# A change to a kernel

A Trainium2 kernel in raw Bass. Each change is traced through the code before it is run; then its result is given, and at the end why.

## The inputs

From the reference program:

~~~python
kernel_name = 'mk_macaron_d1_jaxref_r8_c119d0'
~~~

The reference program's inputs, by name, type and shape:

~~~text
L0_attn_hidden_states: float32 [4, 512, 256]
L0_attn_wq_a: float32 [256, 64]
L0_attn_q_a_norm_w: float32 [64]
L0_attn_wq_b: float32 [64, 2048]
L0_attn_wkv_a: float32 [256, 128]
L0_attn_kv_a_norm_w: float32 [64]
L0_attn_wkv_b: float32 [64, 2048]
L0_attn_wo: float32 [1024, 256]
L0_ffn_gate_kernel: float32 [256, 8]
L0_ffn_w0_kernel: float32 [8, 256, 512]
L0_ffn_w1_kernel: float32 [8, 256, 512]
L0_ffn_wo_kernel: float32 [8, 512, 256]
~~~

## The kernel

This version passes the check below. Parts that the changes do not touch are left out, as marked.

~~~python
import math
from contextlib import ExitStack
import numpy as np
import concourse.bass as bass
from concourse import mybir
F32 = mybir.dt.float32
F32R = mybir.dt.float32r
I32 = mybir.dt.int32
U32 = mybir.dt.uint32
ALU = mybir.AluOpType
ACT = mybir.ActivationFunctionType
AX = mybir.AxisListType
P = 128
B, S, D = 4, 512, 256
T = B * S
NT = T // P
GT = S // P
NG = NT // GT
KC = D // P
GROUPS = (((0, 2), (2, 2), (4, GT), (8, GT), (12, GT)), tuple((2 * g, 2) for g in range(NT // 2)))
GN = 2
E, TOPK, MLP = 8, 2, 512
MC = MLP // P
REGION = T + P
TILES = (T * TOPK + E * (P - 1)) // P
# ... lines 26 to 32 stand in the diff
HALF = ROPE // 2
PAIRS = NH // 2
SCALE = (HD + ROPE) ** -0.5
NPAIR = B * PAIRS
# ... lines 37 to 43 left out
def rope_tables():
    base, factor, fast, slow, orig, mscale = 10000.0, 40.0, 32.0, 1.0, 512, 0.707
    ex = np.arange(0, ROPE, 2, dtype=np.float64) / ROPE
# ... lines 47 to 51 left out
    ramp = np.clip((np.arange(HALF, dtype=np.float64) - low) / (high - low), 0.0, 1.0)
    freq = inter * ramp + extra * (1.0 - ramp)
    ang = np.outer(np.arange(S, dtype=np.float64), freq)
    m = (0.1 * mscale * math.log(factor) + 1.0) / 1.0
    return (np.cos(ang) * m).astype(np.float32), (np.sin(ang) * m).astype(np.float32)
C_ID, C_UP, C_ONE = 0, P, 2 * P
C_IOTA = 3 * P
C_BASE = C_IOTA + E
# ... lines 60 to 66 stand in the diff
C_ALL = C_SIN + S
def constants():
    c = np.zeros((P, C_ALL), np.float32)
    c[:, C_ID:C_ID + P] = np.eye(P)
    c[:, C_UP:C_UP + P] = np.triu(np.ones((P, P)), 1)
    c[:, C_ONE:C_ONE + P] = 1.0
    c[:, C_IOTA:C_IOTA + E] = np.arange(E)
    c[:, C_BASE:C_BASE + E] = np.arange(E) * REGION
# ... lines 75 to 80 stand in the diff
    c[:, C_COS:C_SIN] = np.tile(cos.T, (4, 1))
    c[:, C_SIN:C_ALL] = np.tile(sin.T, (4, 1))
    ids = (np.arange(NT)[None, :] * P + np.arange(P)[:, None]).astype(np.int32)
    return c, ids
class Steps:
    def __init__(self, eng, sem):
        self.eng, self.sem, self.done = eng, sem, 0
    def step(self, ins):
        ins.then_inc(self.sem, 1)
        self.done += 1
    def settle(self):
        self.eng.wait_ge(self.sem, self.done)
def build(nc, x_in, wq_a, qn_w, wq_rope, wq_in, wkv_a, kvn_w, wk_in, wv_in, wo, gate, w0, w1, wout, const, ids_in, out):
    xs = nc.dram_tensor("rows_by_expert", [E * REGION + SPARE * P, ROW], F32, kind="Internal").ap()
    xd = nc.dram_tensor("x_after_moe", [T, D], F32, kind="Internal").ap()
    invd = nc.dram_tensor("inverse_sums", [NPAIR, 2 * S], F32, kind="Internal").ap()
    atd = nc.dram_tensor("attended_transposed", [B * PAIRS * P, S], F32, kind="Internal").ap()
    ctx = ExitStack()
    with ctx:
        def sb(name, shape, dt=F32):
            return ctx.enter_context(nc.sbuf_tensor(name, shape, dt))
        def sem(name):
            return ctx.enter_context(nc.semaphore(name))
        def sems(name, n):
            return [sem(f"{name}{k}") for k in range(n)]
        bank = [ctx.enter_context(nc.psum_tensor(f"bank{k}", [P, 512], F32)) for k in range(8)]
        wraw = sb("expert_weights", [P, 2, WEXP])
        whi = sb("expert_weights_high", [P, 2 * WEXP], F32R)
        wlo_at = -(-nc.sbuf_base // 32) * 32
        wlo = sb("expert_weights_low", [P, 2 * WEXP], F32R)
        wlo_plain = nc.alloc_sbuf_tensor_at("expert_weights_low_plain", [P, 2 * WEXP], F32, offset=wlo_at)
        parts = sb("split_rows_and_inner", [P, 2 * (3 * D + MLP)], F32R)
        cst = sb("constants", [P, C_ALL])
        ids = sb("token_ids", [P, NT], I32)
        gate_sb = sb("gate_weights", [P, KC, E])
        wproj = sb("attention_in_weights", [P, KC, 3 * HD])
        norm_w = sb("latent_norm_weights", [P, 2])
        kvn_row = sb("latent_norm_row", [HD, HD])
        rows = [sb(f"rows{u}", [P, GT, TOPK, ROW]) for u in range(2)]
        wpair = sb("query_weights", [P, PAIRS, 3, P])
        rows.append(wpair[:, :, :, :].rearrange("p a s n -> p (a s n)")[:, 0:GT * TOPK * ROW]
                    .rearrange("p (t k n) -> p t k n", t=GT, k=TOPK))
# ... lines 123 to 129 stand in the diff
        used = [0]
        def tiny(shape, dt=F32):
# ... lines 132 to 138 stand in the diff
            return v.rearrange(f"p ({' '.join(names)}) -> p {' '.join(names)}", **dict(zip(names, shape)))
        def area(at, shape, parts=P):
            n = int(np.prod(shape))
            v = shared[0:parts, at:at + n]
            names = "abcd"[:len(shape)]
            return v.rearrange(f"p ({' '.join(names)}) -> p {' '.join(names)}", **dict(zip(names, shape)))
        def split_area(t, at, shape):
            n = int(np.prod(shape))
            names = "abcd"[:len(shape)]
            return t[:, at:at + n].rearrange(f"p ({' '.join(names)}) -> p {' '.join(names)}", **dict(zip(names, shape)))
        ident = cst[:, C_ID:C_ID + P]
        iota_e = cst[:, C_IOTA:C_IOTA + E]
        region_at = cst[:, C_BASE:C_BASE + E]
        minus_half = cst[:, C_HALF:C_HALF + NT]
        kcos = cst[:, C_KCOS:C_KSIN].rearrange("p (t c) -> p t c", t=GT)
        ksin = cst[:, C_KSIN:C_COS].rearrange("p (t c) -> p t c", t=GT)
        qcos, qsin = cst[:, C_COS:C_SIN], cst[:, C_SIN:C_ALL]
        stats = tiny([GT, 6])
        mv = tiny([NT, 2])
        veps = tiny([NT])
        rstd = tiny([NT])
# ... lines 160 to 162 left out
        topf = tiny([GT, TOPK])
# ... lines 164 to 174 left out
        slotf = tiny([TOPK, GT])
        slot = [[tiny([TOPK, n], U32) for _, n in GROUPS[0]], [tiny([TOPK, GN], U32) for _ in range(3)]]
        cnt = tiny([E])
        over = tiny([E, NT])
# ... lines 179 to 181 left out
        cnt_i = tiny([E], I32)
        texp = tiny([TILES])
        tfirst = tiny([TILES])
        trow = tiny([TILES])
        row_tab = tiny([TILES], I32)
        exp_tab = tiny([TILES], I32)
        fresh = tiny([TILES])
# ... lines 189 to 194 stand in the diff
        rrms = tiny([GT, 2])
        negmax = tiny([8])
        psum = [tiny([8]) for _ in range(2)]
# ... lines 198 to 208 stand in the diff
        xslot = [area(o + k * ROW, [ROW]) for k in range(3)]
        o += 3 * ROW + 2
        gated = area(o, [MLP])
        inter = area(o + MLP, [MLP])
        ysb = [area(o + 2 * MLP + k * D, [D]) for k in range(3)]
        kEh, kOh, cq = (split_area(whi, k * B * S, [B, S]) for k in range(3))
        kEl, kOl = (split_area(wlo, k * B * S, [B, S]) for k in range(2))
        prob = [area(k * S, [S]) for k in range(4)]
        ropeA, ropeB, rope = (area((4 + k) * S, [S]) for k in range(3))
        raw, inv, att = ([area((7 + 2 * n + k) * S, [S]) for k in range(2)] for n in range(3))
        invT = area(13 * S, [P], 8)
# ... lines 220 to 223 left out
        pT = area(F32_SHARED + o, [10, GT, P])
        o += PT_WORDS
        values = area(F32_SHARED + o, [B, GT, HD])
        o += B * GT * HD
        wch, wcl = ([split_area(split, o + (2 * k + par) * 3 * P, [3, P]) for par in range(2)] for k in range(2))
        xTh, xTl = (split_area(parts, k * 3 * D, [3, KC, P]) for k in range(2))
        interTh, interTl = (split_area(parts, 6 * D + k * MLP, [MC, P]) for k in range(2))
        late = wraw[:, :, :].rearrange("p a n -> p (a n)")
        xprep = [late[:, u * GT * D:(u + 1) * GT * D].rearrange("p (a n) -> p a n", a=GT) for u in range(2)]
        m = 2 * GT * D
# ... lines 234 to 241 left out
        attl = [late[:, 0:PAIRS * S].rearrange("p (a n) -> p a n", a=PAIRS), area(F32_SHARED, [PAIRS, S])]
        x2group = [wlo_plain[:, 2 * B * S + k * GT * D:2 * B * S + (k + 1) * GT * D].rearrange("p (a n) -> p a n", a=GT)
                   for k in range(2)]
        xTr = [wvo[:, 0:KC * S // D, :].rearrange("p a n -> p (a n)").rearrange("p (c n) -> p c n", c=KC),
               area(F32_SHARED + PAIRS * S, [KC, S])]
        const_in, x_in_sem = sem("const_in"), sems("x_group_in", NG)
        attw_in, xd_copied = sem("attw_in"), sem("xd_copied")
        zrow_ready = sem("zrow_ready")
        own_v, own_a, own_p = sem("own_v"), sem("own_a"), sem("own_p")
        veps_ready, rstd_ready = sems("veps_ready", 3), sems("rstd_ready", 3)
        xn_ready, xn_psum = sems("xn_ready", 3), sems("xn_psum", 3)
        xn_sb0, xn_sb1 = sems("xn_sb_a", 3), sems("xn_sb_b", 3)
        xn_copied = sems("xn_copied", 2)
        logits_psum, diff_ready, e2_ready = sems("logits_psum", 2), sems("diff_ready", 2), sems("e2_ready", 2)
# ... lines 256 to 262 stand in the diff
        outer_low_ready = sems("expert_outer_low", 2)
        xth_sb, ith_sb = sems("xt_high_sb", 2), sems("it_high_sb", 2)
        xt_psum, xt_sb = sems("xt_psum", 2), sems("xt_sb", 2)
# ... lines 266 to 270 left out
        pool_issue = sem("pool_issue")
        added = [sems(f"added{f}_", 3) for f in range(2)]
        scaled_w, fold_psum = sem("scaled_w"), sem("fold_psum")
        folded_w, folded_v, wa_ready = sem("folded_w"), sem("folded_v"), sem("wa_ready")
        proj_psum, proj_sb, var2_ready, rms_ready = sem("proj_psum"), sem("proj_sb"), sem("var2_ready"), sem("rms_ready")
        keys_ready, kT_psum = sem("keys_ready"), sem("kT_psum")
        k_high, k_low, v_kept = sem("keys_high"), sem("keys_low"), sem("values_kept")
        wc_high, wcur_ready = (sem(f"query_weights_{k}") for k in ("high", "ready"))
        qa_psum, qb_psum, qz_psum = sem("qa_psum"), sem("qb_psum"), sem("qz_psum")
        ropeA_sb, ropeB_sb, rope_ready = sem("ropeA_sb"), sem("ropeB_sb"), sem("rope_ready")
        qz_high, qz_low, rope_high, rope_low = sem("qz_high"), sem("qz_low"), sem("rope_high"), sem("rope_low")
        s_psum, max_ready, exp_ready = sem("s_psum"), sem("max_ready"), sem("exp_ready")
        pT_psum, pT_by_act, pT_by_dve = sem("pT_psum"), sem("pT_by_act"), sem("pT_by_dve")
        o_psum, raw_sb, squares_sb = sem("o_psum"), sem("raw_sb"), sem("squares_sb")
        pinv_ready, invT_psum, invT_sb, inv_stored = sem("pinv_ready"), sem("invT_psum"), sem("invT_sb"), sem("inv_stored")
        inv_in = sems("inv_in", 2)
        att_ready, att_stored = sem("att_ready"), sems("att_stored", 2)
        attl_in = sems("attl_in", 2)
        wo_psum, x2_ready, out_stored = sem("wo_psum"), sem("x2_ready"), sems("out_stored", 2)
# ... lines 290 to 299 left out
        def among(p, *these):
            return isinstance(p, int) and p in these
# ... lines 302 to 308 left out
        def query_bank(p, part):
            return bank[(7, 6, 3)[part]] if among(p, 0) else bank[7]
# ... lines 311 to 319 left out
        def is_last(i, k):
            return isinstance(i, int) and 3 * i + k == TILES - 1
        @block.sync
        def _(sp):
            first = x_in[0].rearrange("(t p) d -> p t d", p=P)
            sp.dma_start(cst[:, 0:C_KCOS], const[:, 0:C_KCOS]).then_inc(const_in, 16)
            sp.dma_start(xall[:, 0:GN, :], first[:, 0:GN, :]).then_inc(x_in_sem[0], 16)
            sp.dma_start(ids[:, :], ids_in).then_inc(const_in, 16)
            sp.dma_start(gate_sb[:, :, :], gate.rearrange("(c p) e -> p c e", p=P)).then_inc(const_in, 16)
            sp.dma_start(xall[:, GN:GT, :], first[:, GN:GT, :]).then_inc(x_rest_in, 16)
            for g in range(1, NG):
                sp.dma_start(xall[:, g * GT:(g + 1) * GT, :],
                             x_in[g].rearrange("(t p) d -> p t d", p=P)).then_inc(x_in_sem[g], 16)
            def load_tables():
                sp.dma_start(cst[:, C_KCOS:C_ALL], const[:, C_KCOS:C_ALL]).then_inc(const_in, 16)
                sp.dma_start(wproj[:, :, 0:2 * HD], wkv_a.rearrange("(c p) n -> p c n", p=P)).then_inc(attw_in, 16)
                sp.dma_start(wproj[:, :, 2 * HD:3 * HD], wq_a.rearrange("(c p) n -> p c n", p=P)).then_inc(attw_in, 16)
                for k in range(2):
                    rows_ = slice(k * HD, (k + 1) * HD)
                    sp.dma_start(norm_w[rows_, 0:1], qn_w.rearrange("(p a) -> p a", a=1)).then_inc(attw_in, 16)
                    sp.dma_start(norm_w[rows_, 1:2], kvn_w.rearrange("(p a) -> p a", a=1)).then_inc(attw_in, 16)
                sp.dma_start(kvn_row[:, :], kvn_w.rearrange("(a n) -> a n", a=1).to_broadcast([HD, HD])).then_inc(attw_in, 16)
            def load_head_weights():
                for k in range(2):
                    sp.dma_start(rope_w[k * HD:(k + 1) * HD].rearrange("p a h n -> p (a h n)"), wq_rope).then_inc(attw_in, 16)
                for to, w in ((qnT, wq_in), (knT, wk_in), (vT, wv_in)):
                    sp.dma_start(to.rearrange("p h n -> p (h n)"), w).then_inc(attw_in, 16)
            def load_output_weights():
                sp.dma_start(stage_o, wo.rearrange("(h v) n -> v h n", v=HD)).then_inc(attw_in, 16)
            def load_expert(f, e):
                to = wraw[:, bass.ds(e % 2, 1), :].rearrange("p a n -> p (a n)")
                for at, w, chunks, n in ((0, w0, KC, MLP), (KC * MLP, w1, KC, MLP), (2 * KC * MLP, wout, MC, D)):
                    sp.dma_start(to[:, at:at + chunks * n].rearrange("p (c n) -> p c n", c=chunks),
                                 w[bass.ds(e, 1)].rearrange("a (c p) n -> p (a c) n", p=P)).then_inc(w_in[f], 16)
# ... lines 354 to 370 stand in the diff
                        sp.wait_ge(scattered[1][u], 16 * GN * TOPK * ((NT // GN + 2 - u) // 3))
                sp.wait_ge(tables_ready[f], 2)
                def load_rows(t, v, again):
                    at = sp.value_load(row_tab[0:1, bass.ds(t, 1)], min_val=0, max_val=E * REGION + (SPARE - 1) * P)
                    if again:
                        sp.wait_ge(tag_sb[f], t - 2)
                    sp.dma_start(xslot[v], xs[bass.ds(at, P), :]).then_inc(slots_in[f][v], 16)
                load_rows(0, 0, False)
                load_rows(1, 1, False)
                sp.wait_ge(wlo_ready[f], 2)
# ... lines 381 to 383 left out
                def step(i, k):
                    t = i * 3 + k
                    if not isinstance(i, int) or t < TILES - 2:
# ... lines 387 to 398 stand in the diff
                        sp.wait_ge(outer_low_ready[f], e)
                        sp.wait_ge(w_in[f], e * 48 + 48)
                        load_expert(f, e + 1)
                expert_steps(sp, step)
                for v in range(3):
                    sp.wait_ge(added[f][v], 16 * TILES // 3)
            moe(0)
            def load_prep(g):
                if g > 1:
# ... lines 408 to 417 stand in the diff
            def spread(p, par):
                sp.wait_ge(invT_sb, p + 1)
                sp.dma_start(invd[p:p + 1, :].rearrange("a (k q) -> (a k) q", k=8), invT).then_inc(inv_stored, 16)
                sp.wait_ge(inv_stored, (p + 1) * 16)
                for hh in range(2):
                    sp.dma_start(inv[par][hh * HD:(hh + 1) * HD], invd[p:p + 1, hh * S:(hh + 1) * S].to_broadcast([HD, S])).then_inc(inv_in[par], 16)
# ... lines 424 to 428 left out
            spread(0, 0)
            spread(1, 1)
            load_prep(3)
# ... lines 432 to 440 stand in the diff
                    sp.wait_ge(xn_ready[2], (g - 1) * GT // GN)
                sp.dma_start(x2group[g % 2], xd[g * S:(g + 1) * S, :]
                             .rearrange("(t p) d -> p t d", p=P)).then_inc(x_in_sem[g % 2], 16)
# ... lines 444 to 453 left out
            for p in (NPAIR - 4, NPAIR - 3):
                store(p, p % 2)
                spread(p + 2, p % 2)
            sp.wait_ge(o_psum, NPAIR)
            load_attended(1)
            for p in (NPAIR - 2, NPAIR - 1):
                store(p, p % 2)
            for g in range(NG):
# ... lines 462 to 466 left out
                elif g + 2 == NG:
# ... lines 468 to 474 left out
        def _(pool):
            nc.gpsimd.memset(zrow[:, 0:D + 1], 0.0).then_inc(zrow_ready, 1)
            nc.gpsimd.memset(zrow[:, D + 1:ROW].bitcast(I32), SKIP).then_inc(zrow_ready, 1)
            def root(n, at, count):
                nc.gpsimd.tensor_tensor(rstd[:, bass.ds(at, count)], veps[:, bass.ds(at, count)],
                                        minus_half[:, 0:count], ALU.pow).then_inc(rstd_ready[n], 1)
            def scatter(f, g, ks=range(TOPK)):
                pool.wait_ge(slots_ready[f], g + 1)
                pool.wait_ge(xn_copied[f], g + 1)
                for k in ks:
                    for j in range(GROUPS[f][g][1]):
                        nc.gpsimd.indirect_dma_start(
                            out=xs, out_offset=bass.IndirectOffsetOnAxis(ap=group_slots(f, g)[:, k, j:j + 1], axis=0),
                            in_=group_rows(f, g)[:, j, k, :], in_offset=None).then_inc(scattered[f][0 if f == 0 else g % 3], 16)
            def add_results(f, dst):
                def outer_low(e):
                    par = e % 2
                    pool.wait_ge(whi_ready[f], e * 3 + 3)
                    nc.gpsimd.tensor_tensor(wlo[:, bass.ds(par * WEXP + 2 * WPIECE, WPIECE)],
                                            wraw[:, bass.ds(par, 1), 2 * WPIECE:3 * WPIECE].rearrange("p a n -> p (a n)"),
                                            whi[:, bass.ds(par * WEXP + 2 * WPIECE, WPIECE)].bitcast(F32),
                                            ALU.subtract).then_inc(outer_low_ready[f], 1)
                pool.wait_ge(tables_ready[f], 2)
                for t in range(TILES):
# ... lines 499 to 506 stand in the diff
                        out=dst, out_offset=bass.IndirectOffsetOnAxis(ap=tag[:, t, 1:2].bitcast(U32), axis=0),
                        in_=ysb[v], in_offset=None, bounds_check=T - 1, oob_is_err=False,
                        compute_op=ALU.add).then_inc(added[f][v], 16)
                    if t + 1 < TILES:
                        with pool.If(e > 0):
                            outer_low(e)
            pool.wait_ge(const_in, 48)
            for g, (t, n) in enumerate(GROUPS[0]):
                pool.wait_ge(veps_ready[0], g + 1)
                root(0, t, n)
                if g >= 2:
# ... lines 518 to 524 stand in the diff
                src = wpair[:, p % PAIRS, :, :]
                if p > 1:
                    pool.wait_ge(qz_psum, p - 1)
                nc.gpsimd.tensor_copy(wch[par], src).then_inc(wc_high, 1)
                pool.wait_ge(wc_high, p + 1)
                pool.sem_inc(pool_issue, 1)
                nc.gpsimd.tensor_tensor(wcl[par], src, wch[par].bitcast(F32), ALU.subtract).then_inc(wcur_ready, 1)
            def rope_sum(p):
                if not among(p, 0):
                    pool.wait_ge(rope_low, p * 2)
                pool.wait_ge(ropeB_sb, p + 1)
                nc.gpsimd.tensor_tensor(rope, ropeA, ropeB, ALU.add).then_inc(rope_ready, 1)
            def rope_lower(p, par):
                for hh in range(1 if among(p, 0) else 2):
# ... lines 539 to 545 left out
            def multiply(p, par):
# ... lines 547 to 550 left out
                nc.gpsimd.tensor_tensor(att[par], raw[par], inv[par], ALU.mult).then_inc(att_ready, 1)
# ... lines 552 to 563 left out
            def norm_tiles(g):
                pool.wait_ge(rstd_ready[1], g + 2)
                for j in range(GT):
                    x = xprep[g % 2][:, j, :]
                    ins = G.tensor_scalar(x, x, mv[:, j:j + 1, 0:1].rearrange("p a b -> p (a b)"),
                                          rstd[:, j:j + 1], ALU.subtract, ALU.mult)
                ins.then_inc(xn_ready[1], 1)
            def turn_keys(g):
                pool.wait_ge(proj_sb, g * 2 + 2)
                for n, (x, table) in enumerate(((HD, kcos), (HD + 1, ksin), (HD + 1, kcos), (HD, ksin))):
                    own.step(G.tensor_tensor(rt[n], proj[:, :, x:2 * HD:2], table, ALU.mult))
            def scale_keys(g):
                own.settle()
                pool.wait_ge(k_low, g * 3)
                for at in (0, 2 * HD):
                    G.tensor_tensor(keys[:, :, at:at + HALF], rt[0], rt[1], ALU.subtract)
                    G.tensor_tensor(keys[:, :, at + HALF:at + HD], rt[2], rt[3], ALU.add)
                pool.wait_ge(rms_ready, g + 1)
                for k in range(2):
                    G.tensor_tensor(cqn[:, :, k * HD:(k + 1) * HD], proj[:, :, 2 * HD:3 * HD],
                                    rrms[:, :, 1:2].to_broadcast([P, GT, HD]), ALU.mult)
                G.tensor_tensor(keys[:, :, HD:2 * HD], proj[:, :, 0:HD],
                                rrms[:, :, 0:1].to_broadcast([P, GT, HD]), ALU.mult).then_inc(keys_ready, 1)
            def keep_values(g):
                pool.wait_ge(keys_ready, g + 1)
                nc.gpsimd.tensor_copy(values[:, g, :, :], keys[:, :, HD:2 * HD]).then_inc(v_kept, 1)
            pool.wait_ge(const_in, 64)
            root_first(0)
            root_first(1)
            pool.wait_ge(folded_w, 2)
            pool.wait_ge(wa_ready, 1)
# ... lines 595 to 600 stand in the diff
            rope_lower(0, 0)
            load_weights(2, 0)
            def pair(p, par):
# ... lines 604 to 608 left out
                if p + 3 < NPAIR:
                    load_weights(p + 3, 1 - par)
                if p + 1 < NPAIR:
# ... lines 612 to 621 left out
                if p + 2 < NPAIR:
                    rope_sum(p + 2)
            for p in range(NPAIR):
                pair(p, p % 2)
            multiply(NPAIR - 2, 0)
            multiply(NPAIR - 1, 1)
# ... lines 628 to 634 stand in the diff
                    pool.wait_ge(veps_ready[2], g + 3)
                    root(2, 0, GN)
                scatter(1, g, (1,))
# ... lines 638 to 641 left out
        def _(act):
            own = Steps(act, own_a)
            def copy_rows(f, g):
                act.wait_ge(xn_ready[2 * f], g + 1)
                to = group_rows(f, g)
                nc.scalar.copy(to[:, :, 1, 0:D], to[:, :, 0, 0:D]).then_inc(xn_copied[f], 1)
# ... lines 648 to 665 left out
            act.wait_ge(tables_ready[0], 1)
            for e in range(E // 2, E):
                n = act.value_load(cnt_i[0:1, e:e + 1], min_val=0, max_val=T)
                nc.scalar.dma_start(xs[bass.ds(n + e * REGION, P), :], zrow[:, :]).then_inc(tails_zeroed[0], 16)
# ... lines 670 to 678 left out
            def moe(f):
                def xt_high(t, v):
                    act.wait_ge(xt_psum[f], t + 1)
                    nc.scalar.copy(xTh[:, v, :, :].rearrange("p c n -> p (c n)"), bank[0][:, 0:D]).then_inc(xth_sb[f], 1)
# ... lines 683 to 685 left out
                def step(i, k):
                    t = i * 3 + k
                    if is_first(i, k):
                        xt_high(0, 0)
                    else:
                        e = act.value_load(split_tab[0:1, bass.ds(t, 1)], min_val=0, max_val=E - 1)
                        it_high(t - 1)
                    act.wait_ge(h0_psum[f], t + 1)
                    nc.scalar.activation(gated, bank[4][:, :], ACT.Silu).then_inc(silu_ready[f], 1)
                    if not is_last(i, k):
                        xt_high(t + 1, (k + 1) % 3)
                    if not is_first(i, k):
                        with act.If(e > 0):
                            act.wait_ge(w_in[f], e * 48 + 48)
                            split_high(f, e, 0)
                            split_high(f, e, 1)
                            act.wait_ge(y_psum[f], t)
                            split_high(f, e, 2)
                act.wait_ge(tables_ready[f], 2)
                expert_steps(act, step)
                it_high(TILES - 1)
# ... lines 707 to 717 left out
                act.wait_ge(proj_sb, g * 2 + 2)
                nc.scalar.activation(psq[:, :, 0:3:2, :], proj.rearrange("p t (a n) -> p t a n", a=3)[:, :, 0:3:2, :],
                                     ACT.Square).then_inc(squares_sb, 1)
            def high_keys(g, n, b):
                act.wait_ge(kT_psum, g * 3 + n + 1)
                nc.scalar.copy((kEh, cq, kOh)[n][:, g, :], bank[b][:, :]).then_inc(k_high, 1)
            act.wait_ge(attw_in, 16 * 13)
            act.wait_ge(scaled_w, 1)
            for k in range(2):
                act.wait_ge(fold_psum, k + 1)
                src = bank[4 + k][:, :].rearrange("p (a h n) -> p a h n", a=4, h=2)
                for hh in range(2):
                    last = nc.scalar.activation(wpair[:, 4 * k:4 * k + 4, 2, (1 - hh) * HD:(2 - hh) * HD], src[:, :, hh, :],
                                                ACT.Copy, scale=norm_w[:, 0:1])
                last.then_inc(folded_w, 1)
            def value_weights(k, b):
                act.wait_ge(fold_psum, 2 + k + 1)
# ... lines 735 to 752 left out
            def copy_pT(p, par, k):
                act.wait_ge(pT_psum, p * 8 + k + 1)
                if k == 2 and not among(p, 0):
# ... lines 756 to 810 left out
            for p in range(NPAIR):
                pair(p, p % 2)
            take_inverse(NPAIR - 1)
            for g in range(NT // GN):
                last = g == NT // GN - 1
# ... lines 816 to 820 left out
                copy_rows(1, g)
                if last:
                    split_high(1, 0, 2)
# ... lines 824 to 829 stand in the diff
            own = Steps(dve, own_v)
            V = nc.vector
            def ln_stats(x, at, tiles, signal):
                for j in range(tiles):
                    own.step(V.bn_stats(stats[:, j, :], x[:, j, :]))
                own.settle()
                for j in range(tiles):
                    own.step(V.bn_aggr(mv[:, bass.ds(at + j, 1), :].rearrange("p a b -> p (a b)"), stats[:, j, :]))
                own.settle()
                ins = V.tensor_scalar(veps[:, bass.ds(at, tiles)],
                                      mv[:, bass.ds(at, tiles), 1:2].rearrange("p a b -> p (a b)"),
                                      LN_EPS, None, ALU.add)
# ... lines 842 to 845 left out
            def ln_rows(f, g, x, at):
                for j in range(GROUPS[f][g][1]):
                    ins = V.tensor_scalar(group_rows(f, g)[:, j, 0, 0:D], x[:, j, :],
                                          mv[:, bass.ds(at + j, 1), 0:1].rearrange("p a b -> p (a b)"),
                                          rstd[:, bass.ds(at + j, 1)], ALU.subtract, ALU.mult)
                ins.then_inc(xn_ready[2 * f], 1)
            def norm_rows(g, x):
                dve.wait_ge(scattered[1][g % 3], g // 3 * (16 * GN * TOPK))
# ... lines 854 to 858 left out
            def choose(f, g):
# ... lines 860 to 871 left out
                V.tensor_tensor(diff[:, 0:n].unsqueeze(2), top[:, 0:n, 1:2], top[:, 0:n, 0:1], ALU.subtract).then_inc(diff_ready[f], 1)
# ... lines 873 to 877 left out
                V.tensor_tensor(mask[:, 0:n], hot1[:, 0:n], hot2[:, 0:n], ALU.add).then_inc(mask_ready[f], 1)
# ... lines 879 to 890 left out
            def find_slots(f, g):
# ... lines 892 to 897 left out
                V.tensor_tensor(carry, carry.bitcast(F32), msum, ALU.add).then_inc(carry_ready[f], 1)
# ... lines 899 to 902 left out
                own.step(V.tensor_reduce(slotf[:, 1, 0:n], pl2[:, 0:n], AX.X, ALU.add))
                own.settle()
                V.tensor_copy(group_slots(f, g)[:, :, 0:n], slotf[:, :, 0:n]).then_inc(slots_ready[f], 1)
            def tables(f):
                dve.wait_ge(counts_psum[f], 1)
                own.step(V.tensor_copy(cnt, bank[3][:, 0:E]))
                own.settle()
                V.tensor_copy(cnt_i, cnt).then_inc(tables_ready[f], 1)
                own.step(V.tensor_tensor(over, cnt.unsqueeze(2).to_broadcast([P, E, NT]),
                                         cst[:, C_STEP:C_STEP + NT].unsqueeze(1).to_broadcast([P, E, NT]), ALU.is_gt))
                own.settle()
                own.step(V.tensor_reduce(ntile, over, AX.X, ALU.add))
                own.settle()
                own.step(V.tensor_scalar(ntile, ntile, 1.0, None, ALU.max))
                own.settle()
                own.step(V.tensor_tensor_scan(tend, ntile, zero8, 0.0, ALU.add, ALU.add))
                own.settle()
                own.step(V.tensor_tensor(ge_tab, cst[:, C_J:C_J + TILES].unsqueeze(2).to_broadcast([P, TILES, E]),
                                         tend.unsqueeze(1).to_broadcast([P, TILES, E]), ALU.is_ge))
                own.settle()
                own.step(V.tensor_reduce(texp, ge_tab, AX.X, ALU.add))
                own.settle()
                own.step(V.tensor_tensor(ge_tab, ge_tab, ntile.unsqueeze(1).to_broadcast([P, TILES, E]), ALU.mult))
                own.settle()
                own.step(V.tensor_reduce(tfirst, ge_tab, AX.X, ALU.add))
                own.settle()
                own.step(V.tensor_tensor(tfirst, cst[:, C_J:C_J + TILES], tfirst, ALU.subtract))
                own.step(V.tensor_scalar(trow, texp, float(REGION), None, ALU.mult))
                own.settle()
# ... lines 932 to 937 stand in the diff
                own.step(V.tensor_tensor(fresh[:, 1:TILES], texp[:, 1:TILES], texp[:, 0:TILES - 1], ALU.subtract))
                for ahead, tab in ((1, split_tab), (2, load_tab)):
                    own.settle()
                    own.step(V.tensor_scalar(event, texp, float(E - 1 - ahead), None, ALU.is_le))
                    own.settle()
                    own.step(V.tensor_tensor(event, event, fresh, ALU.mult))
                    own.step(V.tensor_scalar(trow, texp, 1.0, None, ALU.add))
                    own.settle()
                    ins = V.tensor_tensor(tab, trow, event, ALU.mult)
                    if ahead == 1:
                        own.step(ins)
                    else:
                        ins.then_inc(tables_ready[f], 1)
            def split_low(f, e, piece):
                par = e % 2
                dve.wait_ge(whi_ready[f], e * 3 + piece + 1)
                V.tensor_tensor(wlo[:, bass.ds(par * WEXP + piece * WPIECE, WPIECE)],
                                wraw[:, bass.ds(par, 1), piece * WPIECE:(piece + 1) * WPIECE].rearrange("p a n -> p (a n)"),
                                whi[:, bass.ds(par * WEXP + piece * WPIECE, WPIECE)].bitcast(F32),
                                ALU.subtract).then_inc((wlo_ready if piece < 2 else outer_low_ready)[f], 1)
            def moe(f):
                def xt_low(t, v):
                    dve.wait_ge(xth_sb[f], t + 1)
                    V.tensor_tensor(xTl[:, v, :, :].rearrange("p c n -> p (c n)"), bank[0][:, 0:D],
# ... lines 962 to 966 left out
                def multiply(t):
                    dve.wait_ge(h1_psum[f], t + 1)
                    dve.wait_ge(silu_ready[f], t + 1)
                    V.tensor_tensor(inter, gated, bank[5][:, :], ALU.mult).then_inc(inter_ready[f], 1)
                def keep_tag(t, k):
                    V.tensor_copy(tag[:, bass.ds(t, 1), :].rearrange("p a b -> p (a b)").bitcast(I32),
                                  xslot[k % 3][:, D:ROW].bitcast(I32)).then_inc(tag_sb[f], 1)
                def scale(t, i, v):
                    dve.wait_ge(y_psum[f], t + 1)
                    dve.wait_ge(tag_sb[f], t + 1)
                    if not isinstance(i, int) or i > 0:
                        dve.wait_ge(added[f][v], i * 16)
                    V.tensor_scalar(ysb[v], bank[7][:, 0:D], tag[:, bass.ds(t, 1), 0:1].rearrange("p a b -> p (a b)"),
                                    None, ALU.mult).then_inc(y_sb[f], 1)
# ... lines 981 to 986 left out
                def step(i, k):
                    t = i * 3 + k
                    if is_first(i, k):
                        xt_low(0, 0)
                    else:
                        e = dve.value_load(split_tab[0:1, bass.ds(t, 1)], min_val=0, max_val=E - 1)
                        it_low(t - 1)
                    if not is_last(i, k):
                        xt_low(t + 1, (k + 1) % 3)
                    multiply(t)
                    keep_tag(t, k)
                    if not is_first(i, k):
                        with dve.If(e > 0):
                            split_low(f, e, 0)
                        scale(t - 1, i, (k - 1) % 3)
                        with dve.If(e > 0):
                            split_low(f, e, 1)
# ... lines 1004 to 1007 left out
                dve.wait_ge(tables_ready[f], 2)
                expert_steps(dve, step)
                it_low(TILES - 1)
                scale(TILES - 1, TILES // 3 - 1, (TILES - 1) % 3)
            def first_stats(g):
                t, n = GROUPS[0][g]
                dve.wait_ge(x_rest_in if g == 1 else x_in_sem[t // GT], 16)
# ... lines 1015 to 1022 left out
            dve.wait_ge(const_in, 48)
            own.step(V.tensor_copy(rank_ops[:, 0:2 * P], cst[:, C_UP:C_UP + 2 * P]))
            own.step(V.tensor_scalar(carry, iota_e, 0.0, None, ALU.mult))
# ... lines 1026 to 1030 left out
            for g in range(groups):
# ... lines 1032 to 1035 left out
                    xt_out(0, g + 1, xTr[0])
                if g + 3 < groups:
                    first_stats(g + 3)
                find_slots(0, g)
            tables(0)
            moe(0)
            dve.wait_ge(const_in, 64)
            dve.wait_ge(attw_in, 16 * 13)
            own.step(V.tensor_scalar(norm_w[:, 0:1], norm_w[:, 0:1], SCALE, None, ALU.mult))
            own.settle()
            V.tensor_tensor(knT, knT, kvn_row[:, :].unsqueeze(1).to_broadcast([HD, NH, HD]), ALU.mult).then_inc(scaled_w, 1)
            for two in range(2):
                src = rope_w[:, :, :, two:ROPE:2]
                for hh in range(2):
                    at = hh * HD
                    V.tensor_scalar(wpair[:, :, 0, at + two * HALF:at + (two + 1) * HALF], src[:, :, hh, :],
                                    norm_w[:, 0:1], None, ALU.mult)
                    last = V.tensor_scalar(wpair[:, :, 1, at + (1 - two) * HALF:at + (2 - two) * HALF], src[:, :, hh, :],
                                           norm_w[:, 0:1], -1.0 if two else 1.0, ALU.mult, ALU.mult)
# ... lines 1055 to 1061 left out
            def row_variance(g):
                own.settle()
                for j in range(GT):
                    own.step(V.bn_aggr(mv[:, j:j + 1, :].rearrange("p a b -> p (a b)"), stats[:, j, :]))
                own.settle()
                V.tensor_scalar(veps[:, 0:GT], mv[:, 0:GT, 1:2].rearrange("p a b -> p (a b)"),
                                LN_EPS, None, ALU.add).then_inc(veps_ready[1], 1)
            def norm_tiles(g, tiles):
                dve.wait_ge(rstd_ready[1], g + (2 if g > 0 or GT - 1 in tiles else 1))
                for j in tiles:
                    x = xprep[g % 2][:, j, :]
                    ins = V.tensor_scalar(x, x, mv[:, j:j + 1, 0:1].rearrange("p a b -> p (a b)"),
                                          rstd[:, j:j + 1], ALU.subtract, ALU.mult)
                ins.then_inc(xn_ready[1], 1)
            def latent_variance(g):
# ... lines 1077 to 1079 left out
                V.tensor_scalar(rvar, ssq, 1.0 / HD, RMS_EPS, ALU.mult, ALU.add).then_inc(var2_ready, 1)
# ... lines 1081 to 1094 left out
            def scale_values(g):
                V.tensor_tensor(keys[:, :, HD:2 * HD], proj[:, :, 0:HD],
                                rrms[:, :, 0:1].to_broadcast([P, GT, HD]), ALU.mult).then_inc(keys_ready, 1)
# ... lines 1098 to 1120 left out
            def first_rows(half):
# ... lines 1122 to 1129 left out
                V.tensor_scalar(veps[:, 2 * half:2 * half + 2],
                                mv[:, 2 * half:2 * half + 2, 1:2].rearrange("p a b -> p (a b)"),
                                LN_EPS, None, ALU.add).then_inc(veps_ready[1], 1)
# ... lines 1133 to 1151 left out
            def ropes(p, which):
                if which == 0:
# ... lines 1154 to 1156 left out
                    V.tensor_tensor(ropeA, query_bank(p, 0)[:, :], qcos, ALU.mult).then_inc(ropeA_sb, 1)
                else:
                    dve.wait_ge(qb_psum, p + 1)
                    V.tensor_tensor(ropeB, query_bank(p, 1)[:, :], qsin, ALU.mult).then_inc(ropeB_sb, 1)
# ... lines 1161 to 1220 left out
            for t in range(NT):
# ... lines 1222 to 1227 left out
                V.tensor_tensor(x[:, j, :], x[:, j, :], bank[5 + j % 2][:, 0:D], ALU.add).then_inc(x2_ready, 1)
# ... lines 1229 to 1252 left out
        def _(pe):
# ... lines 1254 to 1269 left out
            def ranks(f, g):
# ... lines 1271 to 1277 left out
                mm(bank[3][:, 0:n * E].rearrange("p (t e) -> p t e", e=E), ones_r,
                   carry.unsqueeze(1).to_broadcast([P, n, E]), start=False, stop=True).then_inc(ranks_psum[f], 1)
# ... lines 1280 to 1282 left out
            def keep_busy(count, b, at=C_COS, columns=S):
                for n in range(count):
                    mm(bank[b][:, 0:columns], ident, cst[:, at:at + columns], start=True, stop=True)
            def moe(f):
# ... lines 1287 to 1330 left out
                def both_hidden(i, k, e, at):
# ... lines 1332 to 1338 left out
                    pe.wait_ge(wlo_ready[f], e * 2 + 2)
# ... lines 1340 to 1342 left out
                def three(i, first):
# ... lines 1344 to 1354 left out
                    if not (isinstance(i, int) and i == TILES // 3 - 1):
# ... lines 1356 to 1364 left out
                pe.wait_ge(tables_ready[f], 2)
# ... lines 1366 to 1370 left out
                with pe.Fori(1, TILES // 3 - 1) as i:
                    three(i, False)
                three(TILES // 3 - 1, False)
            groups = len(GROUPS[0])
            pe.wait_ge(const_in, 48)
            xn_transpose(0, 0)
            for g in range(groups):
                logits(0, g)
                if g + 1 < groups:
# ... lines 1380 to 1387 stand in the diff
            keep_busy(2, 3)
            pe.wait_ge(scaled_w, 1)
            for h in range(NH):
                for k in range(2):
                    last = mm(bank[4 + h // 8][k * HD:(k + 1) * HD, (h % 8) * HD:(h % 8 + 1) * HD], qnT[:, h, :], knT[:, h, :],
                              start=True, stop=True)
                if h % 8 == 7:
                    last.then_inc(fold_psum, 1)
            keep_busy(8, 3)
            def fold_values(k, b):
                for h in range(4 * k, 4 * k + 4):
                    last = mm(bank[b][(h % 2) * HD:(h % 2 + 1) * HD, (h // 2 % 2) * D:(h // 2 % 2 + 1) * D], vT[:, h, :], stage_o[:, h, :],
                              start=True, stop=True)
                last.then_inc(fold_psum, 1)
# ... lines 1402 to 1552 left out
            pe.wait_ge(invT_sb, NPAIR - 1)
# ... lines 1554 to 1556 left out
            for t in range(NT):
# ... lines 1558 to 1560 left out
                if t == 1:
                    pe.wait_ge(raw_sb, NPAIR)
# ... lines 1563 to 1594 left out
def kernel(**inputs):
# ... lines 1596 to 1598 left out
    const, ids = constants()
# ... lines 1600 to 1606 left out
~~~

## The check

Each version is built for the chip and then run in the instruction-level simulator with its race detector on. The run must end, and the outputs must be finite and agree with the reference within bounds. A version can fail by a data race, a semaphore race, a deadlock, NaN or inf, wrong values, a read of memory that it has not written, or a refusal by the build. The simulator fills memory that was never written with NaN and refuses most reads of bytes that still belong to an earlier tile. The race detector takes semaphore waits and drains, with what follows from them, as order. Queue order serves between TensorE's matmuls and transposes, except in the row-tile case below; on another engine it does not order a compute instruction's write after an earlier compute instruction's read, whatever the distance. It also counts as data races, when nothing orders them, two engines on one PSUM bank and 32-partition quadrant, reads included; two matmuls from different row tiles of one tiling mode into one bank and quadrant; and two Pool instructions in which different Q7 cores both read or both write the same 16 partitions, the cores being counted from each operand's start partition. A wait on an engine's compute instruction covers its earlier compute instructions. Most reads of SBUF or PSUM bytes last written under another tensor's name are refused, padding included.

## Change 1, to the kernel above

~~~diff
--- before.py
+++ after.py
@@ -26,7 +26,6 @@
 SPARE = TILES - T * TOPK // P
 ROW = D + 2
 SKIP = 1 << 20
-TAGS = 8
 WEXP = 2 * KC * MLP + MC * D
 WPIECE = WEXP // 3
 NH, HD, ROPE = 16, 64, 64
@@ -60,7 +59,8 @@
 C_J = C_BASE + E
 C_STEP = C_J + TILES
 C_HALF = C_STEP + NT
-C_KCOS = C_HALF + NT
+C_LAND = C_HALF + NT
+C_KCOS = C_LAND + TILES
 C_KSIN = C_KCOS + GT * HALF
 C_COS = C_KSIN + GT * HALF
 C_SIN = C_COS + S
@@ -75,6 +75,7 @@
     c[:, C_J:C_J + TILES] = np.arange(TILES)
     c[:, C_STEP:C_STEP + NT] = np.arange(NT) * P
     c[:, C_HALF:C_HALF + NT] = -0.5
+    c[:, C_LAND:C_LAND + TILES] = 16 * ((np.arange(TILES) - 1) // 3)
     cos, sin = rope_tables()
     c[:, C_KCOS:C_KSIN] = cos.reshape(GT, P, HALF).transpose(1, 0, 2).reshape(P, -1)
     c[:, C_KSIN:C_COS] = sin.reshape(GT, P, HALF).transpose(1, 0, 2).reshape(P, -1)
@@ -123,7 +124,7 @@
         wvo = sb("value_out_weights", [P, PAIRS, D])
         zrow = sb("empty_rows", [P, ROW])
         rank_ops = sb("rank_operands", [P, 2 * P + GT * E + E], F32R)
-        small = sb("small", [P, 1200])
+        small = sb("small", [P, 1280])
         shared_at = -(-nc.sbuf_base // 32) * 32
         shared = sb("shared", [P, F32_SHARED + F32R_SHARED])
         split = nc.alloc_sbuf_tensor_at("shared_split", [P, F32R_SHARED], F32R, offset=shared_at + 4 * F32_SHARED)
@@ -132,7 +133,7 @@
             n = int(np.prod(shape))
             v = small[:, used[0]:used[0] + n]
             used[0] += n
-            assert used[0] <= 1200
+            assert used[0] <= 1280
             if dt != F32:
                 v = v.bitcast(dt)
             names = "abcd"[:len(shape)]
@@ -189,6 +190,8 @@
         event = tiny([TILES])
         split_tab = tiny([TILES], I32)
         load_tab = tiny([TILES], I32)
+        alone = tiny([TILES])
+        land_tab = tiny([TILES], I32)
         tag = tiny([TILES, 2])
         ssq = tiny([GT, 2])
         rvar = tiny([GT, 2])
@@ -198,11 +201,12 @@
         pinv = [tiny([8]) for _ in range(2)]
         xall = area(0, [NT, D])
         o = NT * D
-        o += 5 * P
+        o = 2 * GT * D + 3 * ROW + 2 + 2 * MLP + 3 * D
+        o += -o % 4
         rows0 = area(o, [NT, TOPK, ROW])
         rope_w = area(o, [PAIRS, 2, ROPE])
         qnT, knT, vT = (area(o + (k + 1) * NH * HD, [NH, HD], HD) for k in range(3))
-        stage_o = area(o + 4 * NH * HD, [NH, D], HD)
+        stage_o = area(o + NT * TOPK * ROW, [NH, D], HD)
         o = 2 * GT * D
         ge_tab = area(o, [TILES, E])
         o = 2 * GT * D
@@ -256,7 +260,7 @@
         mask_ready, ranks_psum = sems("mask_ready", 2), sems("ranks_psum", 2)
         slots_ready = sems("slots_ready", 2)
         scattered = [sems("scattered0_", 1), sems("scattered1_", 3)]
-        x_rest_in, rows_sent = sem("x_rest_in"), sem("rows_sent")
+        x_rest_in = sem("x_rest_in")
         carry_ready, counts_psum, tables_ready, tails_zeroed = sems("carry_ready", 2), sems("counts_psum", 2), sems("tables_ready", 2), sems("tails_zeroed", 2)
         slots_in = [sems(f"slots_in{f}_", 3) for f in range(2)]
         w_in, whi_ready, wlo_ready = sems("expert_in", 2), sems("expert_high", 2), sems("expert_low", 2)
@@ -354,17 +358,19 @@
             load_expert(0, 0)
             load_expert(0, 1)
             sp.dma_start(xd, x_in.rearrange("b s d -> (b s) d")).then_inc(xd_copied, 16)
+            load_tables()
+            load_output_weights()
             sp.wait_ge(zrow_ready, 2)
             for k in range(SPARE):
                 at = E * REGION + k * P
                 sp.dma_start(xs[at:at + P, :], zrow[:, :]).then_inc(tails_zeroed[0], 16)
             def moe(f):
+                sp.wait_ge(tables_ready[f], 1)
+                for e in range(E // 2):
+                    n = sp.value_load(cnt_i[0:1, e:e + 1], min_val=0, max_val=T)
+                    sp.dma_start(xs[bass.ds(n + e * REGION, P), :], zrow[:, :]).then_inc(tails_zeroed[f], 16)
+                sp.wait_ge(tails_zeroed[f], 16 * (E if f else E + SPARE))
                 if f == 0:
-                    sp.wait_ge(tables_ready[f], 1)
-                    for e in range(E // 2):
-                        n = sp.value_load(cnt_i[0:1, e:e + 1], min_val=0, max_val=T)
-                        sp.dma_start(xs[bass.ds(n + e * REGION, P), :], zrow[:, :]).then_inc(tails_zeroed[f], 16)
-                    sp.wait_ge(tails_zeroed[f], 16 * (E + SPARE))
                     sp.wait_ge(scattered[0][0], 16 * NT * TOPK)
                 else:
                     for u in range(3):
@@ -387,12 +393,8 @@
                         load_rows(t + 2, (k + 2) % 3, not isinstance(i, int) or t > 0)
                     if is_first(i, k):
                         return
-                    if f == 0 and among(t, 2):
-                        load_tables()
                     if f == 0 and among(t, 3):
                         load_head_weights()
-                    if f == 0 and among(t, TILES - 2):
-                        load_output_weights()
                     e = sp.value_load(load_tab[0:1, bass.ds(t, 1)], min_val=0, max_val=E - 2)
                     with sp.If(e > 0):
                         sp.wait_ge(wlo_ready[f], e * 2)
@@ -408,10 +410,6 @@
                     sp.wait_ge(xn_psum[1], 2 * (g - 2) + 2)
                 sp.dma_start(xprep[g % 2], xd[g * S:(g + 1) * S, :]
                              .rearrange("(t p) d -> p t d", p=P)).then_inc(x_in_sem[g % 2], 16)
-            def empty_rows(p):
-                n = E * REGION // NPAIR
-                sp.dma_start(xs[p * n:(p + 1) * n, :].rearrange("(p k) c -> p k c", k=TAGS),
-                             zrow[0:n // TAGS, :].unsqueeze(1).to_broadcast([n // TAGS, TAGS, ROW])).then_inc(tails_zeroed[1], 16)
             def store(p, par):
                 sp.wait_ge(att_ready, p + 1)
                 sp.dma_start(atd[p * P:(p + 1) * P, :], att[par]).then_inc(att_stored[par], 16)
@@ -432,9 +430,6 @@
             for p in range(NPAIR - 4):
                 store(p, p % 2)
                 spread(p + 2, p % 2)
-                empty_rows(p)
-                if p >= NPAIR - 8:
-                    empty_rows(p + 4)
             def load_x(g):
                 if g > 1:
                     sp.wait_ge(out_stored[g % 2], 16)
@@ -499,8 +494,14 @@
                     v = t % 3
                     if t + 1 < TILES:
                         e = pool.value_load(split_tab[0:1, t + 1:t + 2], min_val=0, max_val=E - 1)
+                    if t > 3:
+                        landed = pool.value_load(land_tab[0:1, t:t + 1], min_val=16, max_val=16 * (TILES // 3))
                     pool.wait_ge(y_sb[f], t + 1)
-                    if t > 0:
+                    if t > 1:
+                        pool.wait_ge(added[f][(v - 2) % 3], (t - 2) // 3 * 16 + 16)
+                    if t > 3:
+                        pool.wait_ge(added[f][(v - 1) % 3], landed)
+                    elif t > 0:
                         pool.wait_ge(added[f][(v - 1) % 3], (t - 1) // 3 * 16 + 16)
                     pool.sem_inc(pool_issue, 1)
                     nc.gpsimd.indirect_dma_start(
@@ -518,7 +519,6 @@
                     scatter(0, g - 2)
             for g in range(len(GROUPS[0]) - 2, len(GROUPS[0])):
                 scatter(0, g)
-            pool.sem_inc(rows_sent, 1)
             pool.wait_ge(xd_copied, 16)
             add_results(0, xd)
             def load_weights(p, par):
@@ -595,6 +595,7 @@
             load_weights(0, 0)
             root_rows(1)
             root_latents(0)
+            pool.wait_ge(fold_psum, 6)
             keep_values(0)
             load_weights(1, 1)
             rope_sum(0)
@@ -628,7 +629,6 @@
             for g in range(2):
                 pool.wait_ge(veps_ready[2], g + 1)
                 root(2, 0, GN)
-            pool.wait_ge(tails_zeroed[1], 16 * NPAIR)
             for g in range(NT // GN):
                 scatter(1, g, (0,))
                 if g + 2 < NT // GN:
@@ -824,6 +824,10 @@
                 choice_exp(1, g)
             for piece in range(3):
                 split_high(1, 1, piece)
+            act.wait_ge(tables_ready[1], 1)
+            for e in range(E // 2, E):
+                n = act.value_load(cnt_i[0:1, e:e + 1], min_val=0, max_val=T)
+                nc.scalar.dma_start(xs[bass.ds(n + e * REGION, P), :], zrow[:, :]).then_inc(tails_zeroed[1], 16)
             moe(1)
         @block.vector
         def _(dve):
@@ -932,6 +936,9 @@
                 own.step(V.scalar_tensor_tensor(trow, tfirst, float(P), trow, ALU.mult, ALU.add))
                 own.step(V.tensor_scalar(texp, texp, float(E - 1), None, ALU.min))
                 own.settle()
+                own.step(V.tensor_scalar(alone, tfirst, 0.0, 16.0, ALU.is_equal, ALU.mult))
+                own.settle()
+                own.step(V.tensor_tensor(land_tab, alone, cst[:, C_LAND:C_LAND + TILES], ALU.add))
                 own.step(V.tensor_copy(row_tab, trow))
                 own.step(V.tensor_copy(exp_tab, texp))
                 own.step(V.memset(fresh[:, 0:1], 0.0))
@@ -1380,8 +1387,8 @@
                     xn_transpose(0, g + 1)
                 ranks(0, g)
             counts(0)
-            pe.wait_ge(rows_sent, 1)
-            keep_busy(5, 4, C_ID, 3 * P)
+            pe.wait_ge(scattered[0][0], 16 * (NT * TOPK - 4))
+            keep_busy(6, 4, C_ID, 3 * P)
             moe(0)
             pe.wait_ge(const_in, 64)
             pe.wait_ge(attw_in, 16 * 13)
~~~

### Trace

1. Hunks in order.
 - `TAGS` goes. `C_LAND` adds TILES constant columns. `small` grows from 1200 to 1280 words.
 - `alone` and `land_tab` are new.
 - `rows0` and `stage_o` move in `shared`.
 - `rows_sent` goes.
 - SP issues `load_tables()` and `load_output_weights()` right after the `xd` copy.
 - Tail zeroing by counts now also serves f=1, and `empty_rows` goes.
 - `add_results` waits two tiles back, plus `landed`.
 - Pool gains `fold_psum` 6 and loses `tails_zeroed[1]`.
 - ACT zeroes four tails for f=1.
 - DVE computes `land_tab`.
 - PE waits on `scattered[0][0]` at 16*(NT*TOPK-4) and runs six busy matmuls.

2. Constants. TILES = (4096+1016)//128 = 39. The first constant DMA covers `cst[:, 0:C_KCOS]`, so C_LAND arrives with it. Two new `tiny` arrays take 78 words, and the limit rose by 80. The old use was at most 1200, so the new one is at most 1278 and the assert holds. SBUF grows by (39+80)*4 = 476 bytes per partition. The total cannot be formed, because F32_SHARED stands in left-out lines.

3. Areas. The new offset is 2048+776+1024+768 = 4616, divisible by 4. `rows0` takes 16*2*258 = 8256 words and ends at 12872. `stage_o` runs from 12872 to 16968. Does the early `stage_o` load meet live data? `xall` ends at 4096, `ge_tab` at 2360 and `ysb` at 4616. `rope_w` to `vT` run from 4616 to 8712, inside `rows0`; they load at t=3, after the scatters have been waited for. The printed first-phase buffers placed by fixed offsets lie below `stage_o`. What lies at F32_SHARED and above is not fully printed, so nothing is claimed there.

4. Does keeping values overwrite `stage_o`? `pool.wait_ge(fold_psum, 6)` stands before `keep_values(0)`. Increments are 2 from the head loop and one per `fold_values` call. Further calls are in left-out lines; four calls make 6. This fits, but is not proved.

5. `attw_in`. `load_tables` gives 2+4+1 = 7 increments of 16, the head weights 2+3 = 5, and the output weights 1, so 13 in all. The printed waits ask for 16*13, the full total. Moving two loads early leaves that wait unambiguous.

6. `const_in`. SP issues these DMAs on it:
 - `cst[:, 0:C_KCOS]`, +16
 - `ids`, +16
 - `gate_sb`, +16
 - inside `load_tables`, `cst[:, C_KCOS:C_ALL]`, +16

 Pool, DVE and PE each start with `wait_ge(const_in, 48)`. Before the change the fourth DMA was issued at t=2 of `moe(0)`. That is behind `sp.wait_ge(tables_ready[f], 2)`, so behind DVE work that followed its own wait at 48. Only three DMAs could then feed 48 for DVE, and the counts behind `tables_ready` also pass through Pool and PE work.

7. Does anything now hold the fourth DMA back? The SP lines run from the x loads through `load_expert(0, 0)`, `load_expert(0, 1)` and the `xd` copy to `load_tables()`. The first wait, `sp.wait_ge(zrow_ready, 2)`, comes after it. Even that wait would not help, since it concerns Pool memsets. So four DMAs are in flight on one semaphore that can reach 64, with three engines waiting at 48. By the Trainium skill's DMA page, completion is not FIFO per issuing engine, and two DMAs in flight on one semaphore can fill each other's count. For instance 16 (tables) + 16 (`cst`) + 16 (`ids`) = 48 while `gate_sb` is still landing. The wait can be met by different increments. In a typical run the tables land last and the values come out right, yet the ambiguity is there.

8. The surrounding code is arranged to avoid this. `x_rest_in` is separate from `x_in_sem[0]`, and `load_expert(f, e + 1)` stands behind `w_in` at e*48+48. Those lines give no order to `const_in`.

9. PE wait. NT*TOPK = 32 scatters each add 16, for a total of 512, and PE waits for 448. GROUPS[0] ends in a group of 4 tiles, so its eight scatters are issued after only `slots_ready` and `xn_copied`. Nothing orders scatters 29 to 32 behind the landing of the first 28. Their early engine increments can help reach 448. The matmuls behind it read `cst` only, so no data hangs on it, but the wait has the same ambiguous form. Deadlock is excluded, because 512 is reached without PE.

10. `land_tab`. `tfirst` is the tile's index in its expert. `alone` is 16 where `tfirst` is 0, as for an expert's first tile, else 0. Then `land_tab[t]` = 16*((t-1)//3) + alone.
 - t=4: 16, or 32 for a first tile.
 - t=20: 96, or 112.
 - t=38: 192, or 208. The maximum is 16*13 = 208, so the range holds.

 `own.settle()` separates `alone` from its reader, and `tables_ready` 2 follows on the same engine before Pool loads the table.

11. Does relaxing the wait lose additions? For an inner tile, t-1 may still be in flight while t accumulates into `dst`. The skill's DMA page says an accumulate beside another access of the same bytes can lose one write. Within one expert a token appears once, so those rows differ. Across experts `alone` demands t-1, and t-2 is always waited for by `(t - 2) // 3 * 16 + 16`. Real rows are disjoint and SKIP rows exceed `bounds_check`. Values hold. Whether the detector takes an indirect destination as its actual rows or as all of `xd` stays open, a lesser risk of B.

12. f=1 zeroing. A tail covers rows n..n+127 of each region. A last tile reaches at most n+127 rows, and n=0 still gets its one tile. Scattered rows lie below n, so the missing `tails_zeroed[1]` wait on Pool is harmless. Four DMAs from SP and four from ACT give 16*E = 128, exactly what SP waits for. Spare rows keep their f=0 fill. This part closes.

13. Weighing. The `const_in` fault comes first: the ambiguous wait is at the head of three engines and exists on every schedule, because no printed line stands between the four issues. The PE partial wait is a second case of the same class. The overlapping accumulates are a weaker data-race risk. The forecast is a semaphore race at `wait_ge(const_in, 48)`.

Verdict before the run: it fails with a semaphore race (chance of passing: 12 in 100).

### Result

The version failed with a semaphore race.

~~~text
SemaphoreRace: SP (I-69) increments semaphore 100:const_in from 48 to 64 and is not ordered after Pool (I-1701)'s wait for it >= 48, which can be met by SP (I-54) (incremented it to 16), SP (I-56) (incremented it to 32), SP (I-57) (incremented it to 48) and also by SP (I-56) (incremented it to 32), SP (I-57) (incremented it to 48) and this update: on hardware the wait may pass after either.
~~~

## Trying a fix

Steps 6 and 7 found this: I-69 is the early `load_tables()` constant DMA taking `const_in` from 48 to 64; I-54, I-56 and I-57 are the counted three; I-1701 is Pool's wait. Step 9's partial PE wait, 448 of 512, has the same slip and is mended too.

~~~diff
--- before.py
+++ after.py
@@ -359,4 +359,5 @@
             load_expert(0, 1)
             sp.dma_start(xd, x_in.rearrange("b s d -> (b s) d")).then_inc(xd_copied, 16)
+            sp.wait_ge(const_in, 48)
             load_tables()
             load_output_weights()
@@ -1388,5 +1389,5 @@
                 ranks(0, g)
             counts(0)
-            pe.wait_ge(scattered[0][0], 16 * (NT * TOPK - 4))
+            pe.wait_ge(scattered[0][0], 16 * NT * TOPK)
             keep_busy(6, 4, C_ID, 3 * P)
             moe(0)
~~~

SP issues the fourth `const_in` DMA only after the three counted ones, so every wait at 48 has one set of increments. PE waits for all 512, which no other increment can replace. Neither wait depends on work behind it, so no deadlock follows. Hidden faults may remain: overlapping accumulates into `xd`, or early `stage_o` bytes meeting buffers placed through left-out lines. These are moderate risks. Chance of passing: 70 in 100.

The patched version passed the check.

The run confirms that the two edits together pass the check; the patched version was not run on a chip. Neither hunk was tested alone, so the wait for 512 is not proven necessary. The patch cures the fault: `sp.wait_ge(const_in, 48)` orders the fourth increment after the counted three. It gives up the overlap of those loads with the three counted ones, and PE's lead over the last four scatters. The forecast's remaining risks rested partly on left-out lines.

## Why change 1 failed

The rule that decides it: among DMA increments, one that a wait did not count is safe only if ordered after that wait or after the increments it counted. The Trainium skill's DMA page adds that issue order is not completion order. Before the change, `sp.wait_ge(tables_ready[f], 2)` gave the order. On a chip, Pool could read `minus_half`, or PE `ident`, before those constants land; wrong results there were not run.

The trace in hindsight. The forecast before the change's run was right. Steps 6 and 7 decided it: four increments, waits at 48, no wait between the issues.

Step 6 says "Pool, DVE and PE each start with" the wait; Pool issues two `zrow` memsets first, and DVE a memset and `first_stats(0)`. Step 13 says "no printed line stands between the four issues"; the x loads, two `load_expert` calls and the `xd` copy do, though none waits.

Step 9's second fault, 448 of 512 with the last scatters unordered, was not reported. The patched version lacks it, because PE waits for all 512. Step 9's "512 is reached without PE" holds only for the PE work behind that wait: the slots that the scatters use follow PE's earlier `logits(0, g)` and `ranks(0, g)`.

Steps 3 and 4 rested partly on left-out lines. The patched version keeps that layout, the `fold_psum` wait of 6 and the accumulates of step 11, so the check accepts them.

To carry over. When a DMA is issued earlier, list every wait on the semaphore it increments: for each wait that does not count its increment, something must order that increment after the wait or after the increments that the wait counts, or the DMA needs another semaphore.
